# A change to a kernel

A Trainium2 kernel in Tile for eight cores. Each change is traced through the code before it is run; then its result is given, and at the end why.

## The inputs

From the reference program:

~~~python
kernel_name = 'mk_early_fusion_d1_tok_img512_r4_9b5503'
~~~

The reference program's inputs, by name, type and shape, before any split over the cores:

~~~text
x: bfloat16 [16, 3, 224, 224]
txt: bfloat16 [16, 128, 128]
L0_tok_W_main: bfloat16 [64, 768]
L0_tok_b_main: bfloat16 [64]
L0_tok_W_sx: bfloat16 [16, 768]
L0_tok_b_sx: bfloat16 [16]
L0_tok_W_sy: bfloat16 [16, 768]
L0_tok_b_sy: bfloat16 [16]
L0_tok_ln_g: bfloat16 [128]
L0_tok_ln_b: bfloat16 [128]
L0_attn_Wq: bfloat16 [128, 128]
L0_attn_Wk: bfloat16 [128, 128]
L0_attn_Wv: bfloat16 [128, 128]
L0_attn_gn_weight: bfloat16 [128]
L0_attn_gn_bias: bfloat16 [128]
L0_ffn_gate_w: bfloat16 [8, 128]
L0_ffn_w1: bfloat16 [8, 512, 128]
L0_ffn_w2: bfloat16 [8, 128, 512]
L0_ffn_w3: bfloat16 [8, 512, 128]
L0_ffn_sw1: bfloat16 [512, 128]
L0_ffn_sw2: bfloat16 [128, 512]
~~~

## The kernel

This version passes the check below.

~~~python
import numpy as np
import concourse.bass as bass
import concourse.tile as tile
from concourse import mybir
from concourse.libnrt import (
    PhysicalAddress,
    get_dma_mask_from_physical,
    logical_to_physical_core_id,
)
DT = mybir.dt
F32, F32R, BF16, FP16 = DT.float32, DT.float32r, DT.bfloat16, DT.float16
ACTF = mybir.ActivationFunctionType
ALU = mybir.AluOpType
AX = mybir.AxisListType
EPS = 1e-5
S = 324
NI = 196
CK = [(0, 98), (98, 98), (196, 128)]
CAP = 128
OVF = 64
NOV = 9
NCK = 8 + (NOV + 1) // 2
NSLOT = CAP * 9
GROUP = [list(range(8))]
_ALL8 = ("core_a", "core_b", "hbm")
def input_shard_spec():
    return {
        "x": (_ALL8, None, None, None),
        "txt": (_ALL8, None, None),
        "L0_ffn_w1": (_ALL8, None, None),
        "L0_ffn_w2": (_ALL8, None, None),
        "L0_ffn_w3": (_ALL8, None, None),
    }
def _tables():
    D = 128
    sv = (np.arange(0, D, 2, dtype=np.float64) + 0.4 * D) / (1.4 * D)
    sc = sv[None] ** (np.arange(S)[:, None] / 512.0)
    fr = 1.0 / 10000.0 ** (np.arange(64) / 64.0)
    ang = np.arange(S)[:, None] * fr[None]
    sin = np.repeat(np.sin(ang) * sc, 2, -1)
    cos = np.repeat(np.cos(ang) * sc, 2, -1)
    sin[:, 0::2] *= -1.0
    dec = np.broadcast_to(0.9 ** np.arange(S)[None, :], (128, S))
    p = np.arange(128)
    ident = np.eye(128)
    vdec = np.stack([0.9 ** -(float(s0) + p) for s0, _ in CK], 1)
    phi = ((p % 64 < 48) & (p % 16 >= 8)).astype(float)[:, None]
    plo = ((p % 64 < 48) & (p % 16 < 8)).astype(float)[:, None]
    even = ((p // 16) % 2 == 0).astype(float)[:, None]
    prow = np.stack([p + 128.0 * k + 1.0 for k in range(NCK)], 1)
    const = np.concatenate([
        8.0 - np.arange(8),
        np.arange(8) * CAP + 1.0,
        CAP + OVF * np.arange(NOV),
        (np.arange(8)[None, :] <= np.arange(8)[:, None]).reshape(-1).astype(float),
        np.arange(NOV),
    ])
    const = np.broadcast_to(const[None, :], (128, const.size))
    valid = np.stack([(p < CK[j % 3][1]).astype(float) for j in range(6)], 1)
    a1 = np.concatenate([phi, plo, even, 1 - even, prow, valid, vdec, const], 1).astype(np.float32)
    a2 = np.concatenate([cos.T, sin.T, dec], 1).astype(np.float32)
    cmask = (p[:, None] <= p[None, :]).astype(float)
    bdiag = (p[:, None] // 16 == p[None, :] // 16).astype(float)
    lstrict = (p[:, None] < p[None, :]).astype(float)
    perm = np.concatenate([np.concatenate([16 * g + np.arange(16), 64 + 16 * g + np.arange(16)]) for g in range(4)])
    b = np.concatenate([ident, bdiag, ident[perm], ident[perm].T, cmask, lstrict], 1).astype(np.float32)
    iota = np.broadcast_to(np.arange(1, NSLOT + 1)[None, :], (128, NSLOT)).astype(np.float16)
    return a1, a2, b, iota, np.eye(128).astype(np.float16)
def kernel(tc, ins, outs):
    import ml_dtypes
    nc = tc.nc
    out = outs[0]
    ta1, ta2, tb, tiota, tid16 = _tables()
    d_a1 = nc.inline_tensor(ta1, name="tab_a1")
    d_a2 = nc.inline_tensor(ta2, name="tab_a2")
    d_b = nc.inline_tensor(tb.astype(ml_dtypes.bfloat16), name="tab_b")
    d_iota = nc.inline_tensor(tiota, name="tab_iota")
    d_id16 = nc.inline_tensor(tid16, name="tab_id16")
    from contextlib import ExitStack
    from itertools import chain
    with ExitStack() as st:
        P = st.enter_context(tc.tile_pool(name="p", bufs=1))
        W2 = st.enter_context(tc.tile_pool(name="w2", bufs=2))
        R = st.enter_context(tc.tile_pool(name="r", bufs=6, space=bass.MemoryType.PSUM))
        FP = st.enter_context(tc.tile_pool(name="fp", bufs=1, space=bass.MemoryType.PSUM))
        est = ExitStack()
        E = est.enter_context(tc.tile_pool(name="e", bufs=1))
        def bank(dtype=F32, n=512):
            return R.tile([128, n], dtype, name="bk", tag="bk")
        st.enter_context(tc.manual_schedule(engines={mybir.EngineType.Activation}))
        fst = ExitStack()
        fst.enter_context(tc.manual_schedule(engines={mybir.EngineType.PE, mybir.EngineType.DVE, mybir.EngineType.Pool}))
        X = E.tile([128, 14, 224], BF16, name="X")
        WN = E.tile([96, 4, 16, 16], BF16, name="WN")
        A1 = P.tile([128, ta1.shape[1]], F32, name="A1")
        A2 = P.tile([128, 3, S], F32, name="A2")
        B_ = P.tile([128, 768], BF16, name="B_")
        IDB, BDIAG, IDP, IDPT, CMASK, LSTR = (B_[:, 128 * i : 128 * i + 128] for i in range(6))
        txt = P.tile([128, 2, 128], BF16, name="txt")
        nc.vector.memset(WN[:, 3, :, :], 0.0)
        def loadx(eng, b, c):
            eng.dma_start(X[64 * b + 16 * c : 64 * b + 16 * c + 16, :, :], ins["x"][b, c].rearrange("(n p) w -> p n w", p=16))
        nc.sync.dma_start(WN[0:64, 0:3], ins["L0_tok_W_main"][:, :].rearrange("o (c p q) -> o c p q", c=3, p=16))
        nc.scalar.dma_start(WN[64:80, 0:3], ins["L0_tok_W_sx"][:, :].rearrange("o (c p q) -> o c p q", c=3, p=16))
        wsy = ins["L0_tok_W_sy"][:, :].rearrange("o (c p q) -> o c p q", c=3, p=16)
        nc.gpsimd.dma_start(WN[80:96, 0:3, 0:8], wsy[:, :, 8:16])
        nc.scalar.dma_start(WN[80:96, 0:3, 8:16], wsy[:, :, 0:8])
        nc.sync.dma_start(B_[:, 0:512], d_b[:, 0:512])
        nc.sync.dma_start(A1[:, 0:4], d_a1[:, 0:4])
        for c in range(3):
            loadx(nc.sync, 0, c)
        nc.scalar.preload_act_table_set("natural_log_exp_and_others")
        loadx(nc.scalar, 1, 0)
        for c in range(1, 3):
            loadx(nc.gpsimd, 1, c)
        nc.sync.dma_start(A1[:, 4:], d_a1[:, 4:])
        nc.gpsimd.dma_start(txt[:], ins["txt"][:, :, :].rearrange("b t d -> t b d"))
        rows5 = E.tile([5, 128], BF16, name="rows5")
        nc.sync.dma_start(rows5[0:1, :].rearrange("o (g x) -> o g x", g=4)[:, :, 0:16], ins["L0_tok_b_main"][:].rearrange("(o g x) -> o g x", o=1, g=4))
        for name, row, lo in [
            ("L0_tok_b_sx", 0, 16),
            ("L0_tok_b_sx", 0, 48),
            ("L0_tok_b_sy", 0, 80),
            ("L0_tok_b_sy", 0, 112),
            ("L0_tok_ln_g", 1, 0),
            ("L0_tok_ln_b", 2, 0),
            ("L0_attn_gn_weight", 3, 0),
            ("L0_attn_gn_bias", 4, 0),
        ]:
            n = ins[name].shape[0]
            nc.sync.dma_start(rows5[row : row + 1, lo : lo + n], ins[name][:].rearrange("(o p) -> o p", o=1))
        nc.sync.dma_start(A2[:], d_a2[:, :].rearrange("p (a s) -> p a s", a=3))
        qkv = P.tile([128, 3, 128], BF16, name="qkv")
        for i, nm in ((1, "L0_attn_Wk"), (0, "L0_attn_Wq"), (2, "L0_attn_Wv")):
            nc.gpsimd.dma_start(qkv[:, i, :], ins[nm][:, :])
        nc.sync.dma_start(B_[:, 512:768], d_b[:, 512:768])
        w1n = E.tile([128, 4, 128], BF16, name="w1n")
        w3n = E.tile([128, 4, 128], BF16, name="w3n")
        w2n = E.tile([128, 512], BF16, name="w2n")
        nc.gpsimd.dma_start(w1n[:], ins["L0_ffn_w1"][0].rearrange("(c p) d -> p c d", p=128))
        nc.gpsimd.dma_start(w3n[:], ins["L0_ffn_w3"][0].rearrange("(c p) d -> p c d", p=128))
        nc.gpsimd.dma_start(w2n[:], ins["L0_ffn_w2"][0])
        gw = P.tile([8, 128], BF16, name="gw")
        nc.sync.dma_start(gw[:], ins["L0_ffn_gate_w"][:, :])
        s1n = E.tile([128, 4, 128], BF16, name="s1n")
        s2n = E.tile([128, 512], BF16, name="s2n")
        nc.sync.dma_start(s1n[:], ins["L0_ffn_sw1"][:, :].rearrange("(c p) d -> p c d", p=128))
        nc.sync.dma_start(s2n[:], ins["L0_ffn_sw2"][:, :])
        iota = P.tile([128, NSLOT], FP16, name="iota")
        nc.sync.dma_start(iota[:], d_iota[:, :])
        id16 = P.tile([128, 128], FP16, name="id16")
        nc.sync.dma_start(id16[:], d_id16[:, :])
        PHI, PLO, EVEN, ODD = (A1[:, i : i + 1] for i in range(4))
        o = 4
        PROW = A1[:, o : o + NCK]
        o += NCK
        VALID = A1[:, o : o + 6]
        VDEC = A1[:, o + 6 : o + 9]
        o += 9
        PRI, BASE = A1[:, o : o + 8], A1[:, o + 8 : o + 16]
        THR = A1[:, o + 16 : o + 16 + NOV]
        o += 16 + NOV
        LE8 = A1[:, o : o + 64].rearrange("p (a b) -> p a b", a=8)
        CNUM = A1[:, o + 64 : o + 64 + NOV]
        zw = P.tile([128, 512], BF16, name="zw")
        nc.vector.memset(zw[:], 0.0)
        ops = [FP.tile([128, 512], F32, name=f"op{b}", tag=f"fp{b}") for b in range(2)]
        def clear(ap, n):
            nc.tensor.matmul(ap[:, 0:n], zw[0:1, 0:128], zw[0:1, 0:n], start=True, stop=False, skip_group_check=True)
        def keep_busy(k, ap=ops[0]):
            for _ in range(k):
                nc.tensor.matmul(ap[:, S:512], zw[:, 0:128], zw[:, S:512], start=False, stop=False, skip_group_check=True)
        for b in range(2):
            clear(ops[b], 512)
        keep_busy(16)
        onesr = P.tile([128, 128], F32R, name="onesr")
        ones32 = P.tile([128, 128], F32, name="ones32")
        nc.vector.memset(ones32[:], 1.0 / 128.0)
        nc.vector.tensor_copy(onesr[:], ones32[:])
        onesb = P.tile([128, 128], BF16, name="onesb")
        nc.vector.memset(onesb[:], 1.0)
        epsc = P.tile([128, 1], F32, name="epsc")
        nc.vector.memset(epsc[:], EPS)
        ID32_, CEN_, CENP_, CENPT_, GCEN_, MT_, CGR_, gavr = (
            P.tile([128, 128], dt, name=nm)
            for nm, dt in (("ID32", F32), ("CEN", F32), ("CENP", F32), ("CENPT", F32), ("GCEN", F32), ("MT", F32), ("CGR", F32), ("gavr", F32R))
        )
        ID32, CEN, CENP, CENPT, GCEN, MT, CGR = ID32_[:], CEN_[:], CENP_[:], CENPT_[:], GCEN_[:], MT_[:], CGR_[:]
        U = E.tile([128, 16, 128], BF16, name="U")
        XS = E.tile([128, 16, 32], BF16, name="XS")
        YS = E.tile([128, 32, 32], BF16, name="YS")
        nc.vector.memset(U[:, 0:8, 16:32], 0.0)
        nc.vector.memset(U[:, 8:16, 48:64], 0.0)
        nc.vector.memset(XS[:], 0.0)
        nc.vector.memset(YS[:], 0.0)
        VX = P.tile([128, 6, 288], F32, name="VX")
        nc.gpsimd.memset(VX[:].rearrange("p a b -> p (a b)"), 0.0)
        class Stream:
            pass
        def mkstream(name, n, nb, b0, s0, chunks):
            s = Stream()
            s.name, s.n, s.nb, s.b0, s.s0, s.chunks = name, n, nb, b0, s0, chunks
            for t, dt in (("HT", F32), ("XH", BF16), ("XL", BF16), ("KN", F32), ("Q", F32), ("QX", F32)):
                setattr(s, t, P.tile([128, 2 * n if t == "QX" else n], dt, name=f"{t}_{name}"))
            return s
        ST = mkstream("t", 256, 2, 0, NI, [(0, 128, 0, 2), (128, 128, 1, 2)])
        SI = [mkstream(f"i{b}", NI, 1, b, 0, [(0, 98, b, 0), (98, 98, b, 1)]) for b in range(2)]
        def rows(s, name, dtype=F32, k=1):
            nm = f"{name}_{'t' if s is ST else 'i'}"
            return W2.tile([128, k * s.n], dtype, name=nm, tag=nm, bufs=1 if s is ST else 2)
        def rstd(dst, var):
            nc.scalar.activation(dst, var, ACTF.Ln, bias=epsc[:])
            nc.scalar.activation(dst, dst, ACTF.Exp, scale=-0.5)
        def var_rstd(s, sq, avg):
            vp = bank()
            nc.tensor.matmul(vp[:, 0 : s.n], avg, sq[:], start=True, stop=True)
            rs = rows(s, "rs")
            rstd(rs[:], vp[:, 0 : s.n])
            return rs
        def normalize(s, sq, v, bc):
            rs = var_rstd(s, sq, onesr[:])
            yield
            x = rows(s, "x")
            if bc is None:
                nc.vector.tensor_tensor(x[:], v, rs[:], ALU.mult)
            else:
                nc.vector.scalar_tensor_tensor(x[:], v, bc, rs[:], ALU.add, ALU.mult)
            nc.vector.tensor_copy(s.XH[:], x[:])
            nc.vector.tensor_tensor(s.XL[:], x[:], s.XH[:], ALU.subtract)
            yield
        def ln_text(s):
            cp = bank()
            nc.tensor.matmul(cp[:, 0 : s.n], CEN, s.HT[:], start=True, stop=True)
            sq = rows(s, "sq", F32R)
            nc.scalar.activation(sq[:], cp[:, 0 : s.n], ACTF.Square)
            yield
            yield from normalize(s, sq, cp[:, 0 : s.n], None)
        def ln_image(s):
            n = s.n
            t = rows(s, "t")
            nc.vector.tensor_scalar(t[:], tk[s.b0][:, 0:n], bias32[:, 0:1], None, ALU.add)
            cp = bank()
            nc.tensor.matmul(cp[:, 0:n], CENP, t[:], start=True, stop=True, skip_group_check=True)
            sq = rows(s, "sq", F32R)
            nc.scalar.activation(sq[:], cp[:, 0:n], ACTF.Square)
            yield
            nc.tensor.matmul(cp[:, n : 2 * n], MT, t[:], start=True, stop=True, skip_group_check=True)
            yield
            rs = var_rstd(s, sq, onesr[:])
            yield
            v = rows(s, "v")
            nc.vector.tensor_tensor(v[:], cp[:, n : 2 * n], rs[:], ALU.mult)
            sq = rows(s, "sq", F32R)
            nc.scalar.activation(sq[:], v[:], ACTF.Square, bias=bias32[:, 5:6])
            yield
            z = rows(s, "z")
            nc.scalar.activation(z[:], cp[:, 0:n], ACTF.Copy, scale=bias32[:, 1:2])
            nc.gpsimd.tensor_tensor(z[:], z[:], rs[:], ALU.mult)
            nc.gpsimd.tensor_scalar(s.HT[:], z[:], 1.0, bias32[:, 2:3], ALU.mult, ALU.add)
            yield
            yield from normalize(s, sq, v[:], bias32[:, 5:6])
        def front(s):
            n = s.n
            cs = A2[:, 0:2, s.s0 : s.s0 + n // s.nb]
            if s.nb == 2:
                cs = cs.unsqueeze(2).to_broadcast([128, 2, 2, 128])
            def split(ap):
                if s.nb == 2:
                    return ap.rearrange("p (a b t) -> p a b t", a=2, b=2)
                return ap.rearrange("p (a t) -> p a t", a=2)
            ab = []
            for i, nm in ((1, "abk"), (0, "abq")):
                pp = bank()
                for a, w in enumerate((qkv[:, i, :], qkvs[:, i, :])):
                    for xx in (s.XH, s.XL):
                        nc.tensor.matmul(pp[:, a * n : a * n + n], w, xx[:], start=(xx is s.XH), stop=(xx is s.XL), skip_group_check=True)
                t = rows(s, nm, k=2)
                nc.vector.tensor_tensor(split(t[:]), split(pp[:, 0 : 2 * n]), cs, ALU.mult)
                ab.append(t)
            abk, abq = ab
            pv = bank()
            for k, (c0, m, b, ci) in enumerate(s.chunks):
                for xx in (s.XH, s.XL):
                    nc.tensor.matmul(pv[0:m, 128 * k : 128 * k + 128], xx[:, c0 : c0 + m], qkv[:, 2, :], start=(xx is s.XH), stop=(xx is s.XL), skip_group_check=True)
            for k, (c0, m, b, ci) in enumerate(s.chunks):
                vt = VX[0:m, 3 * b + ci, :].rearrange("p (r x) -> p r x", r=2)[:, :, 0:128].rearrange("p r (g h) -> p r g h", g=4)[:, :, :, 0:16]
                nc.scalar.activation(vt, pv[0:m, 128 * k : 128 * k + 128].rearrange("p (g r h) -> p r g h", g=4, r=2), ACTF.Copy, scale=VDEC[0:m, ci : ci + 1])
            r = rows(s, "r")
            nc.gpsimd.tensor_tensor(r[:], abq[:, 0:n], abq[:, n : 2 * n], ALU.add)
            yield 3
            kc = bank()
            nc.tensor.matmul(kc[:, 0:n], CGR, abk[:, 0:n], start=True, stop=False)
            nc.tensor.matmul(kc[:, 0:n], CGR, abk[:, n : 2 * n], start=False, stop=True)
            ksq = rows(s, "sq", F32R)
            nc.scalar.activation(ksq[:], kc[:, 0:n], ACTF.Square)
            sg = rows(s, "sg")
            nc.scalar.activation(sg[:], r[:], ACTF.Exp, scale=-1.0)
            nc.vector.tensor_scalar(sg[:], sg[:], 1.0e18, 1.0, ALU.min, ALU.add)
            dec = A2[:, 2, s.s0 : s.s0 + n // s.nb]
            rd = rows(s, "rd")
            if s.nb == 2:
                nc.gpsimd.tensor_tensor(rd[:].rearrange("p (b t) -> p b t", b=2), r[:].rearrange("p (b t) -> p b t", b=2), dec.unsqueeze(1).to_broadcast([128, 2, 128]), ALU.mult)
            else:
                nc.gpsimd.tensor_tensor(rd[:], r[:], dec, ALU.mult)
            yield 4
            krs = var_rstd(s, ksq, gavr[:])
            nc.scalar.activation(sg[:], sg[:], ACTF.Ln)
            nc.scalar.activation(sg[:], sg[:], ACTF.Exp, scale=-1.0)
            yield 5
            nc.vector.scalar_tensor_tensor(s.KN[:], kc[:, 0:n], bias32[:, 3:4], krs[:], ALU.mult, ALU.mult)
            nc.vector.tensor_scalar(s.KN[:], s.KN[:], bias32[:, 4:5], None, ALU.add)
            for par, mask in enumerate((EVEN, ODD)):
                nc.vector.scalar_tensor_tensor(s.QX[:, par * n : par * n + n], rd[:], mask, sg[:], ALU.mult, ALU.mult)
            nc.gpsimd.tensor_tensor(s.Q[:], s.QX[:, 0:n], s.QX[:, n : 2 * n], ALU.add)
            yield 6
        def residual(s, c0, m, b, ci):
            s0 = CK[ci][0]
            for xx in (s.XH, s.XL):
                nc.tensor.matmul(ops[b][:, s0 : s0 + m], IDB, xx[:, c0 : c0 + m], start=False, stop=False, skip_group_check=True)
        def scores(s):
            nm = f"sc_{'t' if s is ST else 'i'}"
            m = s.chunks[0][1]
            sc = W2.tile([128, 4, 4, m], F32, name=nm, tag=nm, bufs=1 if s is ST else 2)
            sps = [bank() for _ in range(4)]
            qx = s.QX[:].rearrange("p (r t) -> p r t", r=2)
            for k, (c0, _, _, _) in enumerate(s.chunks):
                for g in range(4):
                    nc.tensor.matmul(
                        sps[g][0:m, 2 * k * m : 2 * k * m + 2 * m], s.KN[32 * g : 32 * g + 32, c0 : c0 + m], qx[32 * g : 32 * g + 32, :, c0 : c0 + m],
                        start=True, stop=True, skip_group_check=True,
                    )
            return sc, sps
        def mask(s, t, gs):
            sc, sps = t
            m = s.chunks[0][1]
            for g in gs:
                cm = CMASK[0:m, 0:m].unsqueeze(1).to_broadcast([m, 4, m])
                pv = sps[g][0:m, 0 : 4 * m].rearrange("p (k s) -> p k s", k=4)
                if g < 3 or s is ST:
                    nc.vector.tensor_tensor(sc[0:m, g, :, :], pv, cm, ALU.mult)
                else:
                    raw = W2.tile([128, 4, m], F32, name="raw", tag="raw", bufs=1)
                    nc.scalar.copy(raw[0:m], pv)
                    nc.gpsimd.tensor_tensor(sc[0:m, g, :, :], raw[0:m], cm, ALU.mult)
        def attend(t, k, m, b, ci, last):
            sc = t[0]
            s0 = CK[ci][0]
            for par in range(2):
                for g in range(4):
                    nc.tensor.matmul(
                        ops[b][32 * g : 32 * g + 32, s0 : s0 + m],
                        VX[0:m, 3 * b + ci, 128 * par + 32 * g : 128 * par + 32 * g + 32],
                        sc[0:m, g, 2 * k + par, :],
                        start=False, stop=(last and par == 1), skip_group_check=True,
                    )
        def ktrans(b):
            s = SI[b]
            ktp = bank()
            for k in range(2):
                nc.tensor.transpose(ktp[0:98, 128 * k : 128 * k + 128], s.KN[:, 98 * k : 98 * k + 98], ID32)
            kt = rows(s, "kt", k=2)
            nc.scalar.copy(kt[0:98, 0:256], ktp[0:98, 0:256])
            return kt
        def states(b, kt):
            stp = bank()
            def vfull(ci):
                return VX[0:98, 3 * b + ci, :].rearrange("p (r x) -> p r x", r=2)[:, :, 0:128].rearrange("p r (g h) -> p g r h", g=4)[:, :, :, 0:16]
            for k in range(2):
                nc.tensor.matmul(stp[:, 128 * k : 128 * k + 128], kt[0:98, 128 * k : 128 * k + 128], vfull(k), start=True, stop=True)
            ss = W2.tile([128, 2, 128], F32, name="ss", tag="ss")
            nc.vector.tensor_tensor(ss[:], stp[:, 0:256].rearrange("p (k d) -> p k d", k=2), BDIAG.unsqueeze(1).to_broadcast([128, 2, 128]), ALU.mult)
            nc.vector.tensor_tensor(ss[:, 1, :], ss[:, 0, :], ss[:, 1, :], ALU.add)
            return ss
        def cross(ss, s, c0, m, b, ci):
            s0 = CK[ci][0]
            for g in range(4):
                nc.tensor.matmul(
                    ops[b][32 * g : 32 * g + 32, s0 : s0 + m],
                    ss[:, ci - 1, 32 * g : 32 * g + 32],
                    s.Q[:, c0 : c0 + m],
                    start=False, stop=True, skip_group_check=True,
                )
        WQ = E.tile([96, 16, 2, 64], BF16, name="WQ")
        wsrc = WN[:].rearrange("o c p q -> o q (c p)")
        for dup in range(2):
            nc.vector.tensor_copy(WQ[:, 0:8, dup, :], wsrc[:, 0:8, :])
            nc.scalar.copy(WQ[:, 8:16, dup, :], wsrc[:, 8:16, :])
        qkvs = P.tile([128, 2, 128], BF16, name="qkvs")
        for i in (1, 0):
            nc.gpsimd.tensor_copy(qkvs[:, i, 0::2], qkv[:, i, 1::2])
            nc.gpsimd.tensor_copy(qkvs[:, i, 1::2], qkv[:, i, 0::2])
        for k in range(2):
            tp = bank(BF16, 1024)
            tv = tp[:, 0:768].rearrange("p (q o) -> p q o", q=8)
            keep_busy(6)
            for i in range(8):
                nc.tensor.transpose(tv[:, i, :], WQ[:, 8 * k + i, :, :].rearrange("o a b -> o (a b)"), B_[0:96, 0:96])
            sx, sy = tv[:, :, 64:80], tv[:, :, 80:96]
            q0 = 8 * k
            ug = U[:, q0 : q0 + 8, :].rearrange("p q (g x) -> p q g x", g=4)
            nc.vector.tensor_copy(ug[:, :, :, 0:16], tv[:, :, 0:64].rearrange("p q (g x) -> p q g x", g=4))
            if k == 0:
                nc.vector.tensor_copy(U[:, 8:16, 16:32], sx)
            else:
                nc.vector.tensor_copy(U[:, 0:8, 48:64], sx)
            nc.scalar.copy(XS[:, 8 - q0 : 16 - q0, 16:32], sx)
            nc.vector.tensor_scalar(U[:, q0 : q0 + 8, 80:96], sy, PHI, None, ALU.mult)
            nc.vector.tensor_scalar(U[:, q0 : q0 + 8, 112:128], sy, PLO, None, ALU.mult)
            nc.scalar.activation(YS[:, q0 : q0 + 8, 16:32], sy, ACTF.Copy, scale=PLO)
            nc.scalar.activation(YS[:, 16 + q0 : 24 + q0, 16:32], sy, ACTF.Copy, scale=PHI)
            if k == 0:
                for b in range(2):
                    tp = bank()
                    nc.tensor.matmul(tp[:, 0:128], txt[:, b, :], IDB, start=True, stop=True)
                    nc.scalar.copy(ST.HT[:, 128 * b : 128 * b + 128], tp[:, 0:128])
                nc.vector.tensor_scalar(CEN, IDB, -1.0 / 128.0, None, ALU.add)
                nc.vector.tensor_scalar(CENP, IDP, -1.0 / 128.0, None, ALU.add)
                nc.vector.tensor_scalar(CENPT, IDPT, -1.0 / 128.0, None, ALU.add)
                nc.vector.tensor_copy(ID32, IDB)
                nc.vector.tensor_scalar(gavr[:], BDIAG, 1.0 / 16.0, None, ALU.mult)
                nc.vector.scalar_tensor_tensor(CGR, BDIAG, -1.0 / 16.0, IDB, ALU.mult, ALU.add)
        bias32 = P.tile([128, 8], F32, name="bias32")
        lt = ln_text(ST)
        ft = front(ST)
        next(lt)
        keep_busy(4)
        tk = [bank(), bank()]
        def win(b, nh0, nh1, nw0, nw1, q):
            return X[64 * b : 64 * b + 48, nh0:nh1, 16 * nw0 + q : 16 * (nw1 - 1) + q + 1 : 16]
        def tko(b, lo, hi, nh0, nh1, nw0, nw1):
            return tk[b][lo:hi, 0:NI].rearrange("p (n w) -> p n w", n=14)[:, nh0:nh1, nw0:nw1]
        for q in range(16):
            for b in range(2):
                nc.tensor.matmul(tko(b, 0, 128, 0, 14, 0, 14), U[64 * b : 64 * b + 48, q, :], win(b, 0, 14, 0, 14, q), start=(q == 0), stop=False, skip_group_check=True)
        bp = bank()
        nc.tensor.matmul(bp[:, 0:5], rows5[:], B_[0:5, 0:5], start=True, stop=True)
        nc.vector.tensor_copy(bias32[:, 0:5], bp[:, 0:5])
        nc.vector.tensor_scalar(GCEN, CEN, bias32[:, 1:2], None, ALU.mult)
        next(lt)
        for q in range(16):
            if q == 8:
                nc.tensor.matmul(bp[:, 8:136], CENPT, GCEN, start=True, stop=True, skip_group_check=True)
                nc.tensor.matmul(bp[:, 5:6], CEN, bias32[:, 2:3], start=True, stop=True, skip_group_check=True)
                nc.vector.tensor_copy(MT, bp[:, 8:136])
                nc.vector.tensor_copy(bias32[:, 5:6], bp[:, 5:6])
            last = q == 15
            for g, (w, on, inn, ow, iw) in enumerate([
                (XS[:, q, :], (0, 14), (0, 14), (0, 13), (1, 14)),
                (XS[:, (8 + q) % 16, :], (0, 14), (0, 14), (1, 14), (0, 13)),
                (YS[:, q, :], (0, 13), (1, 14), (0, 14), (0, 14)),
                (YS[:, 16 + q, :], (1, 14), (0, 13), (0, 14), (0, 14)),
            ]):
                if g < 2 and q >= 8:
                    continue
                for b in range(2):
                    nc.tensor.matmul(tko(b, 32 * g, 32 * g + 32, *on, *ow), w[64 * b : 64 * b + 48], win(b, *inn, *iw, q + 8 * (g == 1)), start=False, stop=last or (g < 2 and q == 7), skip_group_check=True)
        H2 = [P.tile([128, S], F32, name=f"H2_{b}") for b in range(2)]
        X2 = P.tile([128, 2, S], BF16, name="X2")
        li = [ln_image(s) for s in SI]
        fi = [front(s) for s in SI]
        def step(gens):
            for g in gens:
                next(g)
        step(li)
        step(li)
        next(lt)
        step(li)
        step(li)
        next(ft)
        step(li)
        step(li)
        step(li)
        wmine = E.tile([128, 1536], BF16, name="wmine")
        for g, wsb in enumerate([w1n[:].rearrange("p c d -> p (c d)"), w3n[:].rearrange("p c d -> p (c d)"), w2n[:]]):
            tp = bank(BF16, 1024)
            for c in range(4):
                nc.tensor.transpose(tp[:, 128 * c : 128 * c + 128], wsb[:, 128 * c : 128 * c + 128], IDB)
            nc.vector.tensor_copy(wmine[:, 512 * g : 512 * g + 512], tp[:, 0:512])
        WE = P.tile([128, 8, 1536], BF16, name="WE")
        with tc.collective(replica_groups=GROUP, shared_outs=[WE[:]], sems=1) as cc:
            inc = cc.remote_dma_broadcast_einops(WE[:], wmine[:], remote_sem=cc.sems[0], repeat="R p f -> S p R f")
            cc.wait_inc(cc.sems[0], inc, acquire=[WE[:]])
        step(fi)
        next(ft)
        sw1T = P.tile([128, 512], BF16, name="sw1T")
        sw2T = P.tile([128, 512], BF16, name="sw2T")
        for dst, wsb in ((sw1T, s1n[:].rearrange("p c d -> p (c d)")), (sw2T, s2n[:])):
            tp = bank(BF16, 1024)
            for c in range(4):
                nc.tensor.transpose(tp[:, 128 * c : 128 * c + 128], wsb[:, 128 * c : 128 * c + 128], IDB)
            nc.vector.tensor_copy(dst[:], tp[:, 0:512])
        gsum = P.tile([8, 1], F32, name="gsum")
        gc = P.tile([8, 128], F32, name="gc")
        gT = P.tile([128, 8], F32, name="gT")
        nc.vector.tensor_reduce(gsum[:], gw[:], AX.X, ALU.add)
        nc.vector.tensor_scalar(gsum[:], gsum[:], 1.0 / 128.0, None, ALU.mult)
        nc.vector.tensor_scalar(gc[:], gw[:], gsum[:], None, ALU.subtract)
        est.close()
        L = st.enter_context(tc.tile_pool(name="l", bufs=1, reuse_waits="tile"))
        next(ft)
        step(fi)
        next(ft)
        tp = bank()
        nc.tensor.transpose(tp[:, 0:8], gc[:], ID32[0:8, 0:8])
        nc.vector.tensor_copy(gT[:], tp[:, 0:8])
        sct = scores(ST)
        mask(ST, sct, (0, 1))
        step(fi)
        mask(ST, sct, (2, 3))
        for b in range(2):
            residual(ST, *ST.chunks[b])
            for ch in SI[b].chunks:
                residual(SI[b], *ch)
        step(fi)
        for b in range(2):
            attend(sct, b, 128, b, 2, False)
        sst = [None, None]
        sci = [None, None]
        kts = [None, None]
        sci[0] = scores(SI[0])
        kts[0] = ktrans(0)
        kts[1] = ktrans(1)
        mask(SI[0], sci[0], (3, 0, 1, 2))
        sci[1] = scores(SI[1])
        sst[0] = states(0, kts[0])
        mask(SI[1], sci[1], (3, 0, 1, 2))
        sst[1] = states(1, kts[1])
        for b in range(2):
            s = SI[b]
            attend(sci[b], 0, 98, b, 0, True)
            cross(sst[b], s, *s.chunks[1])
            attend(sci[b], 1, 98, b, 1, True)
            cross(sst[b], ST, *ST.chunks[b])
            nc.vector.scalar_tensor_tensor(H2[b][:, 0:NI], ops[b][:, 0:NI], 0.0, s.HT[:], ALU.max, ALU.add)
            nc.vector.scalar_tensor_tensor(H2[b][:, NI:S], ops[b][:, NI:S], 0.0, ST.HT[:, 128 * b : 128 * b + 128], ALU.max, ALU.add)
        lg = bank()
        x2r = P.tile([128, 6, 128], BF16, name="x2r")
        for j in range(6):
            nc.tensor.matmul(lg[:, 8 * j : 8 * j + 8], H2[j // 3][:, CK[j % 3][0] : CK[j % 3][0] + 128], gT[:], start=True, stop=True)
        def ln2(b):
            cp = bank()
            nc.tensor.matmul(cp[:, 0:S], CEN, H2[b][:], start=True, stop=True)
            sq = W2.tile([128, S], F32R, name="sq2", tag="sq2")
            nc.scalar.activation(sq[:], cp[:, 0:S], ACTF.Square)
            yield
            vp = bank()
            nc.tensor.matmul(vp[:, 0:S], onesr[:], sq[:], start=True, stop=True)
            rs = W2.tile([128, S], F32, name="rs2", tag="rs2")
            rstd(rs[:], vp[:, 0:S])
            yield
            nc.vector.tensor_tensor(X2[:, b, :], cp[:, 0:S], rs[:], ALU.mult)
            yield
            xp = bank(BF16, 1024)
            for ci, (s0, n) in enumerate(CK):
                nc.tensor.transpose(xp[:, 128 * ci : 128 * ci + 128], X2[:, b, s0 : s0 + 128], IDB)
            nc.vector.tensor_copy(x2r[:, 3 * b : 3 * b + 3, :], xp[:, 0:384].rearrange("p (a d) -> p a d", a=3))
        l0, l1 = ln2(0), ln2(1)
        next(l0)
        next(l1)
        keep_busy(4)
        lgv = lg[:, 0:48].rearrange("p (j e) -> p j e", e=8)
        def small(name, shape, dtype=F32):
            return P.tile(shape, dtype, name=name)
        mx = small("mx", [128, 6])
        nc.vector.tensor_reduce(mx[:], lgv, AX.X, ALU.max)
        oh = small("oh", [128, 6, 8])
        nc.vector.tensor_tensor(oh[:], lgv, mx[:].unsqueeze(2).to_broadcast([128, 6, 8]), ALU.is_ge)
        nc.vector.tensor_tensor(oh[:], oh[:], PRI.unsqueeze(1).to_broadcast([128, 6, 8]), ALU.mult)
        nc.vector.tensor_reduce(mx[:], oh[:], AX.X, ALU.max)
        nc.vector.tensor_tensor(mx[:], mx[:], VALID, ALU.mult)
        ohb = small("ohb", [128, 6, 8], BF16)
        nc.vector.tensor_tensor(ohb[:], PRI.unsqueeze(1).to_broadcast([128, 6, 8]), mx[:].unsqueeze(2).to_broadcast([128, 6, 8]), ALU.is_equal)
        next(l0)
        next(l1)
        rk = bank()
        nc.tensor.matmul(rk[:, 0:48], LSTR, ohb[:].rearrange("p j e -> p (j e)"), start=True, stop=False, skip_group_check=True)
        nc.tensor.matmul(rk[:, 48:56], onesb[:], ohb[:, 0, :], start=False, stop=False, skip_group_check=True)
        for j in range(6):
            lo = j + 1 if j else 1
            hi = 7 if j else 6
            nc.tensor.matmul(
                rk[:, 8 * lo : 8 * hi].rearrange("p (j e) -> p j e", e=8),
                onesb[:],
                ohb[:, j : j + 1, :].to_broadcast([128, hi - lo, 8]),
                start=False,
                stop=(j == 5),
                skip_group_check=True,
            )
        rkv = rk[:, 0:48].rearrange("p (j e) -> p j e", e=8)
        ok = small("ok", [128, 6, 8])
        nc.vector.scalar_tensor_tensor(ok[:], rkv, float(CAP), ohb[:], ALU.is_lt, ALU.mult)
        sl = small("sl", [128, 6, 8])
        nc.vector.tensor_tensor(sl[:], rkv, BASE.unsqueeze(1).to_broadcast([128, 6, 8]), ALU.add)
        nc.vector.tensor_tensor(sl[:], sl[:], ok[:], ALU.mult)
        slot = small("slot", [128, 6])
        nc.vector.tensor_reduce(slot[:], sl[:], AX.X, ALU.add)
        rks = small("rks", [128, 56])
        nc.vector.tensor_copy(rks[:], rk[:, 0:56])
        keep_busy(4)
        recv = P.tile([108, 8, 2, 384], BF16, name="recv")
        nc.gpsimd.memset(recv[:].rearrange("p a b c -> p (a b c)").bitcast(F32), 0.0)
        xs = L.tile([128, 8 * CAP], BF16, name="xs")
        PM = [L.tile([128, 8 * CAP], FP16, name=f"PM{j}") for j in range(6)]
        next(l0)
        next(l1)
        nc.scalar.preload_act_table_set("gelu_and_others")
        def onehot_static(j):
            nc.vector.tensor_scalar(PM[j][:], iota[:, 0 : 8 * CAP], slot[:, j : j + 1], None, ALU.is_equal)
        onehot_static(0)
        onehot_static(1)
        for _ in chain(l0, l1):
            pass
        onehot_static(2)
        gt9 = small("gt9", [128, 8, NOV])
        nc.vector.tensor_tensor(gt9[:], rk[:, 48:56].unsqueeze(2).to_broadcast([128, 8, NOV]), THR.unsqueeze(1).to_broadcast([128, 8, NOV]), ALU.is_gt)
        go = small("go", [128, 6, 8])
        nc.vector.scalar_tensor_tensor(go[:], rkv, float(CAP), ohb[:], ALU.is_ge, ALU.mult)
        nov = small("nov", [128, 8])
        nc.vector.tensor_reduce(nov[:], gt9[:], AX.X, ALU.add)
        pr = small("pr", [128, 8, 8])
        nc.vector.tensor_tensor(pr[:], nov[:].unsqueeze(1).to_broadcast([128, 8, 8]), LE8, ALU.mult)
        inc = small("inc", [128, 8])
        nc.vector.tensor_reduce(inc[:], pr[:], AX.X, ALU.add)
        dd = small("dd", [128, 8])
        nc.gpsimd.tensor_tensor(dd[:], inc[:], nov[:], ALU.subtract)
        nc.gpsimd.tensor_scalar(dd[:], dd[:], float(OVF), float(8 * CAP - CAP + 1), ALU.mult, ALU.add)
        so = small("so", [128, 6, 8])
        nc.gpsimd.tensor_tensor(so[:], rks[:, 0:48].rearrange("p (j e) -> p j e", e=8), dd[:].unsqueeze(1).to_broadcast([128, 6, 8]), ALU.add)
        nc.gpsimd.tensor_tensor(so[:], so[:], go[:], ALU.mult)
        for j in range(3, 6):
            onehot_static(j)
        sloto = small("sloto", [128, 6])
        sall = small("sall", [128, 6])
        slb = P.tile([128, 6, 128], FP16, name="slb")
        def overflow_experts():
            nc.vector.tensor_reduce(sloto[:], so[:], AX.X, ALU.add)
            nc.gpsimd.tensor_tensor(sall[:], slot[:], sloto[:], ALU.add)
            nc.gpsimd.tensor_copy(slb[:], sall[:].unsqueeze(2).to_broadcast([128, 6, 128]))
            le = small("le", [1, NOV, 8])
            nc.vector.tensor_tensor(le[:], inc[0:1].unsqueeze(1).to_broadcast([1, NOV, 8]), CNUM[0:1].unsqueeze(2).to_broadcast([1, NOV, 8]), ALU.is_le)
            eid = small("eid", [1, NOV])
            nc.vector.tensor_reduce(eid[:], le[:], AX.X, ALU.add)
            eidi = small("eidi", [1, NOV + 1], DT.int32)
            nc.vector.tensor_scalar(eidi[:, 0:NOV], eid[:], 7.0, None, ALU.min)
            nc.vector.tensor_copy(eidi[:, NOV : NOV + 1], inc[0:1, 7:8])
            return eidi
        eidi = overflow_experts()
        gt = L.tile([128, 4, 2 * S], BF16, name="gt")
        gps = [bank() for _ in range(2)]
        def gather(j):
            for m in range(2):
                nc.tensor.matmul(gps[m][:], x2r[:, j, :], PM[j][:, 512 * m : 512 * m + 512], start=(j == 0), stop=(j == 5))
        def shared_up(c):
            for b in range(2):
                gp = bank()
                nc.tensor.matmul(gp[:, 0:S], sw1T[:, 128 * c : 128 * c + 128], X2[:, b, :], start=True, stop=True)
                nc.scalar.activation(gt[:, c, S * b : S * b + S], gp[:, 0:S], ACTF.Gelu)
        shared_up(0)
        shared_up(1)
        for j in range(4):
            gather(j)
        shared_up(2)
        gather(4)
        gather(5)
        shared_up(3)
        fp = [FP.tile([128, 512], F32, name=f"fq{b}", tag=f"fp{b}") for b in range(2)]
        nc.scalar.preload_act_table_set("silu_and_others")
        for m in range(2):
            nc.vector.tensor_copy(xs[:, 512 * m : 512 * m + 512], gps[m][:])
        def load_weights(c, w):
            e = nc.sync.value_load(eidi[0:1, c : c + 1], min_val=0, max_val=7)
            nc.sync.dma_start(w, WE[:, bass.ds(e, 1), :].rearrange("p a f -> p (a f)"))
        WO = L.tile([128, 2, 1536], BF16, name="WO")
        for k in range(2):
            load_weights(k, WO[:, k, :])
        PMO = L.tile([128, 6, 128], FP16, name="PMO")
        srow = P.tile([128, 2, S], FP16, name="srow")
        PT = L.tile([128, 9, 2 * S], FP16, name="PT")
        def onehot(dst, k):
            nc.vector.tensor_scalar(dst, srow[:].rearrange("p b s -> p (b s)"), PROW[:, k : k + 1], None, ALU.is_equal)
        ys = P.tile([128, 9, 128], BF16, name="ys")
        hTs = {}
        def up(parts):
            hT = W2.tile([128, 4, CAP], BF16, name="hT", tag="hT", bufs=3)
            p1, p3 = bank(), bank()
            for pp, wo in ((p1, 0), (p3, 512)):
                for c in range(4):
                    lo = 128 * c
                    for w, x in parts:
                        nc.tensor.matmul(pp[:, lo : lo + x.shape[1]], w[:, wo + 128 * c : wo + 128 * c + 128], x, start=True, stop=True, skip_group_check=True)
                        lo += x.shape[1]
            sg = W2.tile([128, 4 * CAP], BF16, name="sg", tag="sg")
            nc.scalar.activation(sg[:], p1[:], ACTF.Silu)
            nc.vector.tensor_tensor(hT[:].rearrange("p a s -> p (a s)"), p3[:], sg[:], ALU.mult)
            return hT
        def down(parts, hT, y):
            yp = bank()
            lo = 0
            for w, x in parts:
                m = x.shape[1]
                for c in range(4):
                    nc.tensor.matmul(yp[lo : lo + m, 0:128], hT[:, c, lo : lo + m], w[:, 1024 + 128 * c : 1024 + 128 * c + 128], start=(c == 0), stop=(c == 3), skip_group_check=True)
                lo += m
            nc.scalar.copy(y, yp[:, 0:128])
        def scatter(y, pt):
            for b in range(2):
                nc.tensor.matmul(fp[b][:, 0:S], y, pt[:, S * b : S * b + S], start=False, stop=False, skip_group_check=True)
        def gather_overflow(pmo, xo):
            go = bank()
            for j in range(6):
                nc.tensor.matmul(go[:, 0:128], x2r[:, j, :], pmo[:, j, :], start=(j == 0), stop=(j == 5))
            nc.scalar.copy(xo, go[:, 0:128])
        XO = L.tile([128, 128], BF16, name="XO")
        work = [[(WE[:, e, :], xs[:, CAP * e : CAP * e + CAP])] for e in range(8)]
        work.append([(WO[:, k, :], XO[:, OVF * k : OVF * k + OVF]) for k in range(2)])
        for i in range(11):
            if i < 9:
                hTs[i] = up(work[i])
            if i == 0:
                for b in range(2):
                    rp = bank()
                    for ci, (s0, n) in enumerate(CK):
                        nc.tensor.matmul(rp[:, s0 : s0 + n], slb[0:n, 3 * b + ci, :], id16[0:n, 0:n], start=True, stop=True)
                    nc.scalar.copy(srow[:, b, :], rp[:, 0:S])
            if i == 1:
                for b in range(2):
                    for c in range(4):
                        nc.tensor.matmul(fp[b][:, 0:S], sw2T[:, 128 * c : 128 * c + 128], gt[:, c, S * b : S * b + S], start=(c == 0), stop=False, skip_group_check=True)
            if i == 2:
                for j in range(6):
                    nc.vector.tensor_scalar(PMO[:, j, :], iota[:, 8 * CAP : 9 * CAP], sloto[:, j : j + 1], None, ALU.is_equal)
            if i == 3:
                gather_overflow(PMO, XO[:])
            if 0 < i < 10:
                down(work[i - 1], hTs[i - 1], ys[:, i - 1, :])
                onehot(PT[:, i - 1, :], i - 1)
            if i > 1:
                scatter(ys[:, i - 2, :], PT[:, i - 2, :])
        fst.close()
        EG = mybir.EngineType
        used = nc.values_load(eidi[0:1, NOV : NOV + 1], [EG.PE, EG.Activation, EG.DVE, EG.SP], min_val=0, max_val=NOV)
        with tc.If(used > 2):
            for c in range(1, (NOV + 1) // 2):
                sh = small(f"sh{c}", [128, 6])
                nc.vector.tensor_scalar(sh[:], sloto[:], float(-128 * c), None, ALU.add)
                for j in range(6):
                    nc.vector.tensor_scalar(PMO[:, j, :], iota[:, 8 * CAP : 9 * CAP], sh[:, j : j + 1], None, ALU.is_equal)
                gather_overflow(PMO, XO[:])
                for k in range(2):
                    load_weights(min(2 * c + k, NOV - 1), WO[:, k, :])
                onehot(PT[:, 0, :], 8 + c)
                hT = up(work[8])
                down(work[8], hT, ys[:, 0, :])
                scatter(ys[:, 0, :], PT[:, 0, :])
        fin = [P.tile([108, 3, 128], BF16, name=f"fin{b}") for b in range(2)]
        for b in range(2):
            oT = W2.tile([128, S], BF16, name="oT", tag="oT")
            nc.vector.tensor_tensor(oT[:], fp[b][:, 0:S], H2[b][:], ALU.add)
            tp = bank(BF16, 1024)
            for j in range(3):
                nc.tensor.transpose(tp[0:108, 128 * j : 128 * j + 128], oT[:, j::3], IDB)
            nc.scalar.copy(fin[b][:].rearrange("p j d -> p (j d)"), tp[0:108, 0:384])
        ov = out[:, :, :].rearrange("(r b) (p j) d -> p r b (j d)", b=2, j=3)
        for b in range(2):
            nc.sync.dma_start(ov[:, 0, b, :], fin[b][:].rearrange("p j d -> p (j d)"))
        with tc.collective(replica_groups=GROUP, shared_outs=[recv[:]], sems=2) as cc:
            for arm in tc.SwitchCoreId([mybir.EngineType.Pool]):
                r = arm.logical % 8
                base_l = arm.logical - r
                phys = [logical_to_physical_core_id(base_l + i, arm.node_id_4, trn_type="TRN2") for i in range(8)]
                pa = PhysicalAddress.from_phys(phys[0], node_id=arm.node_id_4)
                if r:
                    m = get_dma_mask_from_physical(arm.pa.phys, phys[0])
                    for b in range(2):
                        cc.remote_dma(recv[:, r, b, :], fin[b][:].rearrange("p j d -> p (j d)"), remote_sem=cc.sems[b], pid=pa.pnc, routing_id=pa.rid, dma_engine_mask=m)
                else:
                    cc.wait_entry_barrier(synchronizes=[recv[:]])
                    tot = sum(bin(get_dma_mask_from_physical(phys[i], phys[0])).count("1") for i in range(1, 8))
                    for b in range(2):
                        cc.wait_inc(cc.sems[b], tot, acquire=[recv[:, :, b, :]])
        for b in range(2):
            nc.sync.dma_start(ov[:, 1:8, b, :], recv[:, 1:8, b, :])
~~~

## The check

Each version is built for the chip and then run in the instruction-level simulator with its race detector on. The run must end, and the outputs must be finite and agree with the reference within bounds. A version can fail by a data race, a semaphore race, a deadlock, NaN or inf, wrong values, a read of memory that it has not written, or a refusal by the build. The simulator fills memory that was never written with NaN and refuses most reads of bytes that still belong to an earlier tile. Tile gives a tile its slot at its first write; tiles of one tag take their slots in the order in which the code first writes them, while other ready work may be reordered; a deadlock over slots is found when the kernel is built.

## Change 1, to the kernel above

~~~diff
--- before.py
+++ after.py
@@ -211,10 +211,10 @@
         def rstd(dst, var):
             nc.scalar.activation(dst, var, ACTF.Ln, bias=epsc[:])
             nc.scalar.activation(dst, dst, ACTF.Exp, scale=-0.5)
-        def var_rstd(s, sq, avg):
+        def var_rstd(s, sq, avg, name="rs"):
             vp = bank()
             nc.tensor.matmul(vp[:, 0 : s.n], avg, sq[:], start=True, stop=True)
-            rs = rows(s, "rs")
+            rs = rows(s, name)
             rstd(rs[:], vp[:, 0 : s.n])
             return rs
         def normalize(s, sq, v, bc):
@@ -246,19 +246,19 @@
             yield
             nc.tensor.matmul(cp[:, n : 2 * n], MT, t[:], start=True, stop=True, skip_group_check=True)
             yield
-            rs = var_rstd(s, sq, onesr[:])
+            rs = var_rstd(s, sq, onesr[:], "rz")
             yield
             v = rows(s, "v")
             nc.vector.tensor_tensor(v[:], cp[:, n : 2 * n], rs[:], ALU.mult)
             sq = rows(s, "sq", F32R)
             nc.scalar.activation(sq[:], v[:], ACTF.Square, bias=bias32[:, 5:6])
             yield
+            yield from normalize(s, sq, v[:], bias32[:, 5:6])
             z = rows(s, "z")
             nc.scalar.activation(z[:], cp[:, 0:n], ACTF.Copy, scale=bias32[:, 1:2])
             nc.gpsimd.tensor_tensor(z[:], z[:], rs[:], ALU.mult)
             nc.gpsimd.tensor_scalar(s.HT[:], z[:], 1.0, bias32[:, 2:3], ALU.mult, ALU.add)
             yield
-            yield from normalize(s, sq, v[:], bias32[:, 5:6])
         def front(s):
             n = s.n
             cs = A2[:, 0:2, s.s0 : s.s0 + n // s.nb]
@@ -309,9 +309,9 @@
             yield 5
             nc.vector.scalar_tensor_tensor(s.KN[:], kc[:, 0:n], bias32[:, 3:4], krs[:], ALU.mult, ALU.mult)
             nc.vector.tensor_scalar(s.KN[:], s.KN[:], bias32[:, 4:5], None, ALU.add)
-            for par, mask in enumerate((EVEN, ODD)):
-                nc.vector.scalar_tensor_tensor(s.QX[:, par * n : par * n + n], rd[:], mask, sg[:], ALU.mult, ALU.mult)
-            nc.gpsimd.tensor_tensor(s.Q[:], s.QX[:, 0:n], s.QX[:, n : 2 * n], ALU.add)
+            nc.vector.tensor_tensor(s.Q[:], rd[:], sg[:], ALU.mult)
+            nc.scalar.activation(s.QX[:, 0:n], s.Q[:], ACTF.Copy, scale=EVEN)
+            nc.gpsimd.tensor_scalar(s.QX[:, n : 2 * n], s.Q[:], ODD, 0.0, ALU.mult, ALU.add)
             yield 6
         def residual(s, c0, m, b, ci):
             s0 = CK[ci][0]
@@ -336,12 +336,12 @@
             for g in gs:
                 cm = CMASK[0:m, 0:m].unsqueeze(1).to_broadcast([m, 4, m])
                 pv = sps[g][0:m, 0 : 4 * m].rearrange("p (k s) -> p k s", k=4)
-                if g < 3 or s is ST:
+                if g < (2 if s is ST else 3):
                     nc.vector.tensor_tensor(sc[0:m, g, :, :], pv, cm, ALU.mult)
                 else:
-                    raw = W2.tile([128, 4, m], F32, name="raw", tag="raw", bufs=1)
-                    nc.scalar.copy(raw[0:m], pv)
-                    nc.gpsimd.tensor_tensor(sc[0:m, g, :, :], raw[0:m], cm, ALU.mult)
+                    raw = W2.tile([128, 4, 128], F32, name="raw", tag="raw", bufs=2)
+                    nc.scalar.copy(raw[0:m, :, 0:m], pv)
+                    nc.gpsimd.tensor_tensor(sc[0:m, g, :, :], raw[0:m, :, 0:m], cm, ALU.mult)
         def attend(t, k, m, b, ci, last):
             sc = t[0]
             s0 = CK[ci][0]
@@ -461,6 +461,7 @@
         def step(gens):
             for g in gens:
                 next(g)
+        keep_busy(10)
         step(li)
         step(li)
         next(lt)
@@ -468,27 +469,39 @@
         step(li)
         next(ft)
         step(li)
+        keep_busy(4)
+        next(ft)
         step(li)
-        step(li)
+        next(ft)
+        keep_busy(10)
+        step(fi)
         wmine = E.tile([128, 1536], BF16, name="wmine")
         for g, wsb in enumerate([w1n[:].rearrange("p c d -> p (c d)"), w3n[:].rearrange("p c d -> p (c d)"), w2n[:]]):
             tp = bank(BF16, 1024)
             for c in range(4):
                 nc.tensor.transpose(tp[:, 128 * c : 128 * c + 128], wsb[:, 128 * c : 128 * c + 128], IDB)
-            nc.vector.tensor_copy(wmine[:, 512 * g : 512 * g + 512], tp[:, 0:512])
+            nc.scalar.copy(wmine[:, 512 * g : 512 * g + 512], tp[:, 0:512])
         WE = P.tile([128, 8, 1536], BF16, name="WE")
         with tc.collective(replica_groups=GROUP, shared_outs=[WE[:]], sems=1) as cc:
             inc = cc.remote_dma_broadcast_einops(WE[:], wmine[:], remote_sem=cc.sems[0], repeat="R p f -> S p R f")
             cc.wait_inc(cc.sems[0], inc, acquire=[WE[:]])
+        step(li)
+        next(ft)
         step(fi)
-        next(ft)
+        sct = scores(ST)
+        mask(ST, sct, (2, 3, 0, 1))
+        step(fi)
+        for b in range(2):
+            residual(ST, *ST.chunks[b])
+            for ch in SI[b].chunks:
+                residual(SI[b], *ch)
         sw1T = P.tile([128, 512], BF16, name="sw1T")
         sw2T = P.tile([128, 512], BF16, name="sw2T")
         for dst, wsb in ((sw1T, s1n[:].rearrange("p c d -> p (c d)")), (sw2T, s2n[:])):
             tp = bank(BF16, 1024)
             for c in range(4):
                 nc.tensor.transpose(tp[:, 128 * c : 128 * c + 128], wsb[:, 128 * c : 128 * c + 128], IDB)
-            nc.vector.tensor_copy(dst[:], tp[:, 0:512])
+            nc.scalar.copy(dst[:], tp[:, 0:512])
         gsum = P.tile([8, 1], F32, name="gsum")
         gc = P.tile([8, 128], F32, name="gc")
         gT = P.tile([128, 8], F32, name="gT")
@@ -497,20 +510,9 @@
         nc.vector.tensor_scalar(gc[:], gw[:], gsum[:], None, ALU.subtract)
         est.close()
         L = st.enter_context(tc.tile_pool(name="l", bufs=1, reuse_waits="tile"))
-        next(ft)
-        step(fi)
-        next(ft)
         tp = bank()
         nc.tensor.transpose(tp[:, 0:8], gc[:], ID32[0:8, 0:8])
         nc.vector.tensor_copy(gT[:], tp[:, 0:8])
-        sct = scores(ST)
-        mask(ST, sct, (0, 1))
-        step(fi)
-        mask(ST, sct, (2, 3))
-        for b in range(2):
-            residual(ST, *ST.chunks[b])
-            for ch in SI[b].chunks:
-                residual(SI[b], *ch)
         step(fi)
         for b in range(2):
             attend(sct, b, 128, b, 2, False)
~~~

### Trace

1. Hunks in order.
   - `var_rstd` gains `name="rs"`, which selects the row tag.
   - `ln_image` takes its first rstd under the new tag `rz_i` (W2, 2 slots). Its z/HT block moves behind `normalize`.
   - `front` computes `Q` on VectorE, the first half of `QX` on ScalarE and the second half on GpSimd.
   - `mask` sends text groups 2 and 3 through `raw`, which becomes `[128,4,128]` with 2 slots.
   - `keep_busy` is added at three places.
   - The `li`, `ft`, `fi` steps, `scores(ST)`, its mask and the residuals are moved.
   - The `wmine`, `sw1T` and `sw2T` evacuations go from VectorE to ScalarE.

2. Generator counts. `ln_image` now yields after: square of centred t (1), MT product (2), rz (3), v and its square (4), normalize rstd (5), x/XH/XL (6), HT (7).
   - The new text has `step(li)` twice, then `next(lt)`, then two more (one in the unprinted line between hunks, which the kernel shows as `step(li)`). Then one before `keep_busy(4)`, one after it, and one after the collective: 7.
   - `ft` is advanced after li 4, after li 5, after li 6 and after li 7: 4 for the yields 3, 4, 5, 6.
   - `fi` is stepped before `wmine`, after the fourth `ft`, after the mask, and after `gT`: 4.
   - `lt` keeps 3. No `next` runs past an end, and no stage is skipped.

3. Are the moved reads fed?
   - `step(fi)` 1 reads `s.XH` and `s.XL`, written in li 6, which precedes it.
   - `ft` 1 reads text XH/XL, written by the third `next(lt)`.
   - `scores(ST)` reads `KN` and `QX`, written in `ft` 4, two lines earlier.
   - `residual` reads XH/XL and IDB and writes `ops`, cleared near the start.
   - `s.HT` for the images is written in li 7 and first read in the H2 lines.
   - `gT` needs `gc` and `ID32`, both earlier.
   - All of these are written before they are read.

4. Which `rs` does the late z block use? `normalize` is a separate generator with its own local `rs`, so `nc.gpsimd.tensor_tensor(z[:], z[:], rs[:], ALU.mult)` still means the `rz` tile. Had both used the tag `rs_i` with 2 slots, the two normalize tiles in li 5 would have waited on releases in li 7, a cycle under manual order. With `rz_i`, image 0 and image 1 hold one slot each until li 7. `rs_i` is written in li 5, read in li 6, written again in `fi` 3 and read in `fi` 4. That suspicion closes on the new name.

5. Other row tags.
   - `sq_i`: first pair written li 1, read li 3; second written li 4, read li 5; front's `ksq` in `fi` 2, read `fi` 3.
   - `v_i`: written li 4, last read li 6. `z_i`: li 7 only.
   - `sq_t`: ln_text's tile is read by the second `next(lt)`, and `ksq` comes in `ft` 2.
   - `rs_t`: ln_text's tile is read in `lt` 3; krs comes in `ft` 3 and is read in `ft` 4.
   - No tile needs a slot whose holder is read later in program order.

6. PSUM slots: 6 of tag `bk`, plus 2 banks of FP, make 8. Could `cp` of the images, now held until li 7, starve the rest?
   - At li 1: text cp, tk0, tk1, cp0, cp1; bp and the text vp are already finished. Each tk dies at its `t` read.
   - After `lt` 3: cp0, cp1. li 3 adds vp0, vp1, dead at their rstd.
   - `ft` 1: cp0, cp1 plus two pp and one pv, 5.
   - `ft` 2: cp0, cp1, kc_t. `ft` 3 adds a short vp.
   - `fi` 1, per image: cp0, cp1, kc_t plus pp, pp, pv = 6. Image 1's pp waits for image 0's pp, read by a VectorE line already ahead of it.
   - `wmine`: 3 held plus a tp, freed by ScalarE copies.
   - li 7 frees cp0 and cp1; `ft` 4 frees kc_t; `fi` 2 holds kc0 and kc1.
   - `scores(ST)`: 2 plus 4 = 6, exactly full. The next lines mask all four groups, so `fi` 3 finds a bank.
   - `sw1T`, `sw2T`, `gT`: 2 plus one. `fi` 4 frees kc.
   - A strictly rotating ring would already have stopped the base, whose text pv is first written six banks after image 0's cp while that cp is still to be read in li 5. Slots therefore come from the free set, and every wait is for an earlier line.

7. `raw`. Tiles in order: text g2, text g3, image 0 g3, image 1 g3. The first two take the two slots. The third waits for the GpSimd product of text g2, earlier on the Pool queue. Written `raw[0:m, :, 0:m]` and read `raw[0:m, :, 0:m]` match: m is 128 for text and 98 for images, so no unwritten byte is read. GpSimd touches `raw`, CMASK and `sc`, all SBUF; the PSUM source is read by ScalarE, as the Trainium skill's PSUM page demands.

8. New `QX`. `Q` = rd·sg, the even half = Q·EVEN, the odd half = Q·ODD + 0. EVEN and ODD are complementary 0/1 columns, so the old sum of halves equals rd·sg. `sg` is finite through the min with 1e18. ScalarE accepts a per-partition scale (used with Copy for PLO already), and GpSimd's tensor_scalar has an fp32 pointer in A1 and an immediate. All operands are in SBUF. `Q` is written by VectorE before two cross-engine readers, which Tile orders.

9. Collective and Pool. The wait may hold Pool before li 7 and `ft` 4, hence PE at `scores(ST)`. Does any core's send depend on that? `wmine` depends on w1n/w3n/w2n loads, PE transposes and ScalarE copies, all earlier than the wait. Their banks are released by lines ahead of the collective too. No cross-core cycle forms.

10. PSUM flags. `keep_busy` adds zero products to `ops[0][:, 324:512]`, with start False, after `clear`. Residuals and attends use columns 0 to 323. `cp[:, n:2n]` with start clears bits, not data, so the later read of `cp[:, 0:n]` keeps its value. Tile serializes same-bank accesses of two engines.

11. Lifetimes of E. After `est.close()` no line names an E tile; `s1n`, `s2n` and `wmine` are read above it, and `gsum`/`gc` lie in P.

12. Space. Growth: `rz_i` 2·784 = 1568 B; `raw` from 1568 to 4096, 2528 B; together 4096 B.
   - P comes to about 93.5 kB: WE 24576, recv 12288, the streams 15552, VX 6912, the rest about 34 kB.
   - W2 comes to 73808 B: text rows 10240, image rows 25088 with kt, abk, abq and rz, sc 20736, raw 4096, the rest 13648.
   - L is 39120 B and E 28032 B, sharing a region.
   - The peak is about 206.4 kB against about 208 KiB, some 6.5 kB clear. Padding of small tiles takes perhaps 1 kB. It fits.

13. ScalarE copies of bf16 PSUM into bf16 SBUF for `wmine`, `sw1T` and `sw2T` are legal reads. Copy, Square, Ln and Exp keep the loaded set; Gelu is preloaded later as before.

14. Forecast. No fault was found. The riskiest new access is the z block's late read of the first rstd after `normalize` has made its own; `rs = var_rstd(s, sq, onesr[:], "rz")` closes it. The next is the full PSUM at `scores(ST)`, closed by the mask of all four groups that follows at once. A pass is expected, with SBUF space as the main remaining doubt.

Verdict before the run: it passes the check (chance of passing: 88 in 100).

### Result

The version passed the check.

## Why change 1 passed

A near version deadlocked:

~~~text
concourse.bass_interp.DeadlockException: Deadlock detected!
Tile bk_670 (needed by I-674, InstMatmult from kernel.py::328) is waiting for a slot of tag 'bk' (without tag= or offset=, a tile's tag is its name) of pool 'r' (bufs=6); all of that tag's slots are held by bk_465, bk_471, bk_647, bk_657, bk_668, bk_669.
If the tiles on a line above must be live at the same time, raise bufs= for their tag or give some of them another tag.
Core 0, ins I-675, InstMatmult from kernel.py::328 deadlocked waiting for instruction I-674, InstMatmult from kernel.py::328 to start in instruction I-675
[cut]
~~~

From that version to this one:

~~~diff
--- before.py
+++ after.py
@@ -486,4 +486,5 @@
             inc = cc.remote_dma_broadcast_einops(WE[:], wmine[:], remote_sem=cc.sems[0], repeat="R p f -> S p R f")
             cc.wait_inc(cc.sems[0], inc, acquire=[WE[:]])
+        step(li)
         next(ft)
         step(fi)
@@ -491,5 +492,4 @@
         mask(ST, sct, (2, 3, 0, 1))
         step(fi)
-        step(li)
         for b in range(2):
             residual(ST, *ST.chunks[b])
~~~

The point that decides is `scores(ST)`, which opens four `bk` banks at once out of `bufs=6`. `step(fi)` just above it leaves two held by the image `kc` tiles, read last in the fourth `fi` step. So both image `cp` tiles must be free by then. This change moves their last read, `nc.scalar.activation(z[:], cp[:, 0:n], ...)`, into the seventh `li` step; `step(li)` right after the collective runs it, giving 2 + 4 = 6.

The near version ran that step after `step(fi)` below the mask. There cp0, cp1, kc0 and kc1 hold four slots and two score banks fit; the third cannot. The message agrees: counted from the diff's line numbers, line 328 is the matmul in `scores`, and `bk_670` waits while `bk_465`, `bk_471`, `bk_647`, `bk_657`, `bk_668`, `bk_669` hold the six slots. Counting the tiles and instructions that the code creates, the spacing of these numbers fits the two `cp` (six apart), the two `kc` (ten apart) and the first two score tiles, directly before `bk_670`. Releasing `cp` needs a ScalarE line queued behind `nc.scalar.copy(raw[0:m, :, 0:m], pv)`, which needs the missing score matmuls.

The rule is in the code and the message: six slots, a fixed order for TensorE and ScalarE, and every release ahead of the write that needs it.

On a chip. No chip run of this version is shown, and a pass in the simulator leaves that open.

The trace in hindsight. The forecast was right. Step 6 decided it: it counted "2 plus 4 = 6, exactly full" and named the seventh `li` step as what frees the image `cp` tiles.

Step 9, "The wait may hold Pool before li 7", is false: `cc.wait_inc` only declares the count and holds no engine; later accesses of `WE` wait. Step 14, "closed by the mask of all four groups", is false for `scores(ST)`: the earlier `step(li)` makes the four banks fit; the mask only frees them for the third `fi` step.

The row-tag counts and the space total (206388 bytes of about 208 KiB) recount correctly. The pass settles the space doubt for the build; slots drawn from the free set was an inference, which the message's scattered holders support.

To carry over. When a change delays the last read of a PSUM tile or moves a block that opens several banks, count the live tiles of that tag at the block under the fixed engine order, and check that each needed release is issued before it.
